# A change to a kernel

A Trainium2 kernel in raw Bass. Each change is traced through the code before it is run; then its result is given, and at the end why.

## The kernel

This version passes the check below. Parts that the changes do not touch are left out, as marked.

~~~python
import concourse.bass as bass
from concourse import mybir
from contextlib import ExitStack
def gnn_stack_kernel(
    nc, x, src, dst, edge_attr, W0, root, gamma, beta, W_l, W_r, att, bias1,
    gW0, gb0, gW1, gb1, gW2, gb2, W3, b3, out,
):
    fp32 = mybir.dt.float32
    bf16 = mybir.dt.bfloat16
    fp32r = mybir.dt.float32r
    i32 = mybir.dt.int32
    ALU = mybir.AluOpType
    ACT = mybir.ActivationFunctionType
    AX = mybir.AxisListType.X
    P = 128
    N, F = x.shape
    E = src.shape[0]
    D = edge_attr.shape[1]
    KS = W0.shape[0]
    T = (N + P - 1) // P
    TF = N // P
    NR = N - TF * P
    J = 4
    S = 8
    SD = 4
    GE = J * P
    NG = -(-E // (GE * S)) * S
    IT = NG // S
    NB = -(-NG * J // P)
    CH = NB * P
# ... lines 31 to 33 left out
    BG = 28
    BC = BG * J
    NBLK = NG // BG
    TG = 7
    NT = T // TG
    TS = 2 * TG
# ... lines 40 to 45 stand in the diff
    spline_tab = nc.dram_tensor("spline_tab", (T * P, F), fp32).ap()
# ... lines 47 to 52 stand in the diff
        def sb(name, shape, dt=fp32):
            return ctx.enter_context(nc.sbuf_tensor(name, shape, dt))
        def pb(name, cols):
            return ctx.enter_context(nc.psum_tensor(name, [P, cols], fp32))
        def sem(name):
            return ctx.enter_context(nc.semaphore(name))
        X = sb("X", [P, T * F])
        H = sb("H", [P, T * F])
        A = sb("A", [P, T * F])
        R = sb("R", [P, T * F])
        Q = sb("Q", [P, T * 3 * F], bf16)
        Xv, Hv, Av, Rv = (a[:, :].rearrange("p (t f) -> p t f", f=F) for a in (X, H, A, R))
        Qv = Q[:, :].rearrange("p (t s f) -> p t s f", s=3, f=F)
        srci = sb("srci", [P, max(CH, (NBLK + 1) * BC)], i32)
        dstf = sb("dstf", [P, CH])
        idx_block = sb("idx_block", [P, 2 * BC], i32)
        gath = sb("gath", [P, S * J * P])
        bounds = sb("bounds", [1, NB * P // J * 2], i32)
        gath_spline = gath[:, :].rearrange("p (s j c) -> p s j c", s=S, j=J)[:, :, :, 0:F]
        gath_gat = gath[:, :].rearrange("p (s j c) -> p s j c", s=S, j=J)
        gath_sum = gath[:, :].bitcast(bf16).rearrange("p (s j c) -> p s j c", s=S, j=J)[:, :, :, 0:3 * F]
        ident = sb("ident", [P, P])
        ones = sb("ones", [P, P])
        iota_row = sb("iota_row", [P, P])
        tile_base = sb("tile_base", [P, T])
        node_no = sb("node_no", [P, T])
# ... lines 79 to 90 left out
        stage = sb("stage", [P, 2 * TG * P])
        hT = sb("hT", [P, 2 * TG * P])
# ... lines 93 to 103 left out
        raw_dst = A[:, 0:NB * P].bitcast(i32).rearrange("p (b e) -> p b e", b=NB)
        raw_src = A[:, NB * P:2 * NB * P].bitcast(i32).rearrange("p (b e) -> p b e", b=NB)
        rawf_dst = A[:, 2 * NB * P:3 * NB * P].rearrange("p (b e) -> p b e", b=NB)
        raw_att = R[:, 0:NB * P * D].rearrange("p (b e) -> p b e", b=NB)
        rawf_src = H[:, 0:NB * P].rearrange("p (b e) -> p b e", b=NB)
# ... lines 109 to 119 stand in the diff
        neg = Q32[:, o:o + GE]
# ... lines 121 to 126 stand in the diff
        gmax = sb("gmax", [P, 1])
        edge_count = sb("edge_count", [P, 4])
# ... lines 129 to 134 left out
        oT = one_hot[:, :]
        oT32 = one_hot[:, :].bitcast(fp32)
# ... lines 137 to 143 stand in the diff
        psCD = pb("psCD", 1024)
        psC, psD = psCD[:, 0:512], psCD[:, 512:1024]
        psE = pb("psE", 1024)
        ps_turned, ps_product = (psA, psB), (psCD, psE)
        loaded_edges = sem("loaded_edges")
# ... lines 149 to 155 left out
        set_t = sem("set_t")
# ... lines 157 to 168 left out
        middle_ready = sem("middle_ready")
        piece_split = sem("piece_split")
# ... lines 171 to 176 stand in the diff
        table_rows = sem("table_rows")
        table_ready = sem("table_ready")
# ... lines 179 to 185 left out
        block_copied = sem("block_copied")
        gathered = [sem(f"gathered{s}") for s in range(S)]
        slot_free = [sem(f"slot_free{s}") for s in range(S)]
# ... lines 189 to 194 left out
        oh_used = [sem(f"oh_used{j}") for j in range(J)]
        zt_ready = sem("zt_ready")
        spline_sum = sem("spline_sum")
        spline_added = sem("spline_added")
# ... lines 199 to 217 left out
        block = ctx.enter_context(nc.Block())
        SPLINE, GAT, GCN, SAGE = 0, 1, 2, 5
# ... lines 220 to 226 left out
        def wait_apart(eng, register, semaphore, target):
            eng.reg_mov(register, target)
            eng.wait_ge(loaded_edges, 16 * 9)
            eng.wait_ge(semaphore, register)
        def group_bounds(eng, i, regs):
            eng.load(regs, bounds[0:1, bass.ds(i * 2 * S, 2 * S)])
        def tiles(eng, regs, s):
# ... lines 234 to 239 stand in the diff
                eng.reg_mov(r, 0)
            return regs
        def shift(eng, regs, value):
            for k in range(len(regs) - 1, 0, -1):
                eng.reg_mov(regs[k], regs[k - 1])
            eng.reg_mov(regs[0], value)
        def ring(v, back, slots, stride, width=None):
            return bass.ds(((v + (slots - back) % slots) & (slots - 1)) * stride, width or stride)
        def this_visit(eng, visit):
            return eng.snap(visit, min_val=1, max_val=NG * T + LAG)
        LAG = 4
# ... lines 251 to 253 left out
        def _(sp):
# ... lines 255 to 264 left out
            sp.dma_start(raw_att[ER:ER + 1, EB, 0:EL * D], ea[full + ER * P * D:E * D].rearrange("(r e) -> r e", r=1)).then_inc(loaded_edges, 16)
            sp.dma_start(Xv[:, 0:TF, :], x[0:TF * P, :].rearrange("(t p) f -> p t f", p=P)).then_inc(loaded_nodes, 16)
            sp.dma_start(Xv[0:NR, TF, :], x[TF * P:N, :]).then_inc(loaded_nodes, 16)
            sp.wait_ge(rows_float, 1)
            sp.dma_start(dst_rows.rearrange("(b r e) -> r b e", b=NB, r=P), rawf_dst).then_inc(rows_stored, 16)
            sp.wait_ge(bounds_ready, 1)
# ... lines 271 to 276 stand in the diff
                        sp.wait_ge(bc_free[s % SD], i * (S // SD) + (s // SD + 1))
                        row = dst_rows[bass.ds(i * (S * GE) + s * GE, GE)]
                        sp.dma_start(dst_bc[:, s % SD, :],
# ... lines 280 to 285 stand in the diff
                sp.dma_start(rows[:, :, a, :], Av).then_inc(table_ready, 16)
            sp.wait_ge(rows_stored, 16)
# ... lines 288 to 290 left out
            def store_pieces(before):
                for c in range(NS):
# ... lines 293 to 301 stand in the diff
            sp.wait_ge(stored, 32)
        @block.gpsimd
        def _(pool):
            nc.gpsimd.memset(ident[:, :], 0.0).then_inc(pool_step, 1)
# ... lines 306 to 310 left out
            nc.gpsimd.iota(node_no[:, :], [[P, T]], base=0, channel_multiplier=1,
                           allow_small_or_imprecise_dtypes=True).then_inc(pool_step, 1)
# ... lines 313 to 345 stand in the diff
                return v.rearrange("(a f) -> a f", a=1).to_broadcast([P, n])
            for k, v in ((GAM, gamma), (BET, beta), (ATT, att), (B1, bias1), (GB, gb0), (GB + 1, gb1), (GB + 2, gb2), (B3, b3)):
# ... lines 348 to 374 left out
            def stage_tiles(parts, first, func=ACT.Copy):
                K = sum(p.shape[2] for p in parts)
# ... lines 377 to 386 left out
            regs = [act.alloc_register(f"act_bound{k}") for k in range(2 * S)]
# ... lines 388 to 391 left out
            def spline_visit():
# ... lines 393 to 396 left out
                nc.scalar.activation(zt, psA[:, ring(v, 1, 2, GE)], ACT.Copy).then_inc(zt_ready, 1)
            with act.Fori(0, IT) as i:
                group_bounds(act, i, regs)
                for s in range(S):
                    with tiles(act, regs, s):
                        spline_visit()
# ... lines 403 to 408 stand in the diff
            node_step(H[:, :], H[:, :], ACT.Exp)
            layernorm_steps()
# ... lines 411 to 429 left out
            with act.Fori(0, IT) as i:
                group_bounds(act, i, regs)
                for s in range(S):
                    with tiles(act, regs, s) as t:
                        gat_visit(t)
# ... lines 435 to 446 stand in the diff
        def _(pe):
            pe.wait_ge(pool_const, 1)
# ... lines 449 to 461 left out
            def product(K, weights, NW, first, parts=1, staged_before=None):
                with pe.Fori(0, NT // 2) as i:
                    for w in range(2):
                        wait_apart(pe, pe_count, staged, i * (2 * parts) + (staged_before + (w + 1) * parts))
                        for k in range(TG):
                            at = w * TG * P + k * K
# ... lines 468 to 480 left out
            def spline_visit(w):
# ... lines 482 to 484 left out
                for k in range(KS // 2):
                    block = psA[:, bass.ds((v & 1) * GE + k * P, P)]
# ... lines 487 to 495 left out
                for k in range(KS // 2):
                    ins = nc.tensor.matmul(psCD[:, ring(v, 1, 2, GE, F)], zt[:, k * P:(k + 1) * P], w_spline[:, k * F:(k + 1) * F],
# ... lines 498 to 500 left out
            with pe.Fori(0, IT) as i:
                group_bounds(pe, i, regs)
                for s in range(S):
                    pe.wait_ge(z_ready, i * S + (s + 1))
                    with tiles(pe, regs, s):
# ... lines 506 to 511 stand in the diff
                nc.tensor.matmul(psC[:, 0:F], ones[:, :], bn[:, n * F:(n + 1) * F], start=True, stop=True).then_inc(bn_sum, 1)
            product(F, w_gat[:, :], 2 * F, G_GAT, staged_before=NT)
# ... lines 514 to 518 left out
            def gat_visit(s):
# ... lines 520 to 526 left out
                for j in range(J):
                    ins = nc.tensor.transpose(psC[:, j * P:(j + 1) * P], pr[:, j * P:(j + 1) * P], ident[:, :])
# ... lines 529 to 534 left out
                for j in range(J):
                    ins = nc.tensor.matmul(psA[:, bass.ds((v & 1) * GE + j * P, P)], gath_gat[:, s, j, :], ident[:, :],
# ... lines 537 to 544 left out
                for j in range(J):
                    o = pe.snap(slots[3], min_val=0, max_val=(S - 1) * J * P)
                    ins = nc.tensor.matmul(psD[:, 0:F], prT[:, j * P:(j + 1) * P], gath[:, bass.ds(o + j * P, F)],
# ... lines 548 to 550 left out
            with pe.Fori(0, IT) as i:
                group_bounds(pe, i, regs)
                for s in range(S):
                    pe.wait_ge(gathered[s], (i + (GAT * IT + 1)) * (16 * J))
                    with tiles(pe, regs, s):
                        gat_visit(s)
# ... lines 557 to 581 stand in the diff
            chain = [0]
            def link(ins):
                chain[0] += 1
                ins.then_inc(link_sem, 1)
                dve.wait_ge(link_sem, chain[0])
# ... lines 587 to 598 left out
            for n in range((2 + D) * NB):
                b = n % NB
                ps = psA[:, (n % 2) * 512:(n % 2) * 512 + P]
                at = slice(b * P, (b + 1) * P)
                dve.wait_ge(set_t, n + 1)
                if n < NB:
                    V.tensor_copy(dstf[:, at], ps).then_inc(set_e, 1)
                elif n < 2 * NB:
                    V.tensor_copy(srci[:, at], ps).then_inc(set_e, 1)
                else:
                    w = min(P, NG * J - b * P)
# ... lines 610 to 615 stand in the diff
            bi = bnd_i[:, :].rearrange("b (g w) -> b g w", w=2)
            V.tensor_reduce(bf[:, :, 0], psB[0:NB, 0:P].rearrange("b (g j) -> b g j", j=J), AX, ALU.min)
# ... lines 618 to 646 left out
            regs = [dve.alloc_register(f"dve_bound{k}") for k in range(2 * S)]
            visit = dve.alloc_register("dve_visit")
            dve.reg_mov(visit, 0)
            def free_slot(s):
# ... lines 651 to 664 stand in the diff
            def spline_visit(t, chunk_col):
                dve.reg_add(visit, visit, 1)
                shift(dve, then, t)
                for j in range(J):
                    dve.wait_ge(oh_used[j], visit)
                    if chunk_col is None:
                        V.tensor_scalar(oh32r[:, j, :], iota_row[:, :], 0.0, None, ALU.mult).then_inc(oh_ready[j], 1)
                    else:
                        V.tensor_scalar(oh32r[:, j, :], iota_row[:, :], tile_base[:, bass.ds(t, 1)],
                                        dstf[:, bass.ds(chunk_col + j, 1)], ALU.add, ALU.is_equal).then_inc(oh_ready[j], 1)
                dve.wait_ge(spline_sum, visit)
                dve.wait_ge(spline_added, visit)
                u = dve.snap(then[2], min_val=0, max_val=T - 1)
                v = this_visit(dve, visit)
# ... lines 679 to 684 stand in the diff
                group_bounds(dve, i, regs)
                for s in range(S):
                    col = i * (S * J) + s * J
# ... lines 688 to 695 left out
                    dve.wait_ge(gathered[s], (i + 1) * (16 * J))
                    V.tensor_tensor(z[:, s % 2, :, :].rearrange("p j (k f) -> p j k f", f=F),
                                    gath_spline[:, s, :, :].unsqueeze(2).to_broadcast([P, J, KS, F]),
                                    hat8.rearrange("p j a b -> p j (a b)").unsqueeze(3).to_broadcast([P, J, KS, F]),
                                    ALU.mult).then_inc(z_ready, 1)
# ... lines 701 to 706 stand in the diff
                give_back(s)
            def product_steps(first, K, evac):
                with dve.Fori(0, NT // 2) as i:
                    for w in range(2):
                        dve.wait_ge(prod_t, i * 2 + (first + w + 3))
                        V.tensor_copy(hT[0:K, w * TG * P:(w + 1) * TG * P], ps_turned[w][0:K, 0:TG * P]).then_inc(prod_te, 1)
# ... lines 713 to 718 stand in the diff
            ask_act(V.tensor_scalar(s2[:, :], cnt[:, :], 1.0, None, ALU.add))
            V.reciprocal(dinv[:, :], s2[:, :])
            link(V.engine_nop())
            link(V.tensor_tensor(Av, Av, over_features(rdeg[:, :]), ALU.mult))
            def root_out(tiles, ps):
                at = Av[:, tiles, :]
# ... lines 725 to 755 left out
            V.memset(den[:, :], 1.0)
            link(V.tensor_reduce(mx[:, :], Hv, AX, ALU.add))
# ... lines 758 to 763 stand in the diff
                V.memset(a[:, :], 0.0)
            V.memset(pr, 0.0)
# ... lines 766 to 826 left out
            adds = dve.alloc_register("dve_adds")
# ... lines 828 to 834 left out
            def add_sum(count, back):
                dve.reg_add(parts, parts, 1)
                u = dve.snap(then[back], min_val=0, max_val=T - 1)
                v = this_visit(dve, count)
                dve.wait_ge(sum16_ready, count)
                dve.wait_ge(sum_added, adds)
                V.tensor_reduce(row_part[:, :], psAB[:, ring(v, SV - 1, SV, 512, 3 * F)].rearrange("p (s f) -> p f s", f=F),
                                AX, ALU.add).then_inc(parts_added, 1)
                dve.wait_ge(parts_added, parts)
# ... lines 844 to 869 stand in the diff
                for s in range(LAG):
                    give_back(s)
            def split_rows(rows, rest, pieces):
                for c in range(NS + 1):
                    if c < NS:
                        dve.wait_ge(high_ready, pieces + (c + 1))
                        V.tensor_tensor(piece(rest, c), piece(rows, c), piece(Qv[:, :, 0, :], c), ALU.subtract).then_inc(rest_ready, 1)
                    if c > 0:
# ... lines 878 to 883 stand in the diff
                def layer_link(ins):
                    count[0] += 1
                    ins.then_inc(layer_sem, 1)
                    dve.wait_ge(layer_sem, layer * LINKS + count[0])
                V.tensor_copy(w_cur[:, :], w_gcn[:, bass.ds(layer * F, F)]).then_inc(w_ready, 1)
# ... lines 889 to 892 left out
                product_steps(layer * NT + G_GCN, F, gcn_out)
                V.engine_nop().then_inc(rows_ready, 1)
# ... lines 895 to 901 stand in the diff
                layer_link(V.engine_nop())
                assert count[0] == LINKS
            link(V.scalar_tensor_tensor(X[:, :], H[:, :], 0.0, X[:, :], ALU.max, ALU.add))
            layernorm_relu().then_inc(rows_ready, 1)
            link(V.engine_nop())
# ... lines 907 to 913 stand in the diff
                at = Xv[:, tiles, :]
                V.tensor_tensor(at, at, ps[:, 0:TG * F].rearrange("p (t f) -> p t f", f=F), ALU.add)
            product_steps(G_SAGE, 2 * F, sage_out)
            V.engine_nop().then_inc(out_ready, 1)
# ... lines 918 to 935 left out
~~~

## The check

Each version is built for the chip and then run in the instruction-level simulator with its race detector on. The run must end, and the outputs must be finite and agree with the reference within bounds. A version can fail by a data race, a semaphore race, a deadlock, NaN or inf, wrong values, a read of memory that it has not written, or a refusal by the build. The simulator fills memory that was never written with NaN and refuses most reads of bytes that still belong to an earlier tile.

## Change 1, to the kernel above

~~~diff
--- before.py
+++ after.py
@@ -40,6 +40,22 @@
     NS = T // TS
     assert NBLK * BG == NG and NBLK % 2 == 0 and 2 * BG % S == 0 and BG > 2 * S
     assert TS * NS == T and NT % 2 == 0 and KS == 2 ** D and D == 3 and 2 * F == P
+    ID = 21
+    DC = ID * S * J
+    DK = -(-DC // P)
+    DB = ID * S // (2 * BG)
+    SCB = DC // NBLK
+    QT = 4
+    QC = QT * P
+    WQ = 10
+    QROWS = P * T
+    UB = 7
+    NU = T // UB
+    UC = UB * QC
+    ZC = 2 * TG * P
+    KI = 3
+    assert DB * 2 * BG == ID * S and SCB * NBLK == DC and IT - ID == 2 * NU and NU * UB == T
+    assert UC % ZC == 0 and KI * IT >= P and (WQ * QROWS + 1) * QC * 4 < 2 ** 28
     BIG = 1.0e30
     EPS = 1e-5
     SLOPE = 0.2
@@ -47,6 +63,8 @@
     gat_tab = nc.dram_tensor("gat_tab", (T * P, 2 * F), fp32).ap()
     sum_tab = nc.dram_tensor("sum_tab", (T * P, 3 * F), bf16).ap()
     dst_rows = nc.dram_tensor("dst_rows", (CH * P,), fp32).ap()
+    dense = nc.dram_tensor("dense", ((WQ * QROWS + 1) * QC, 1), fp32).ap()
+    dense_rows = dense[0:WQ * QROWS * QC, :].rearrange("(q p x) o -> p q (x o)", q=WQ, p=P)
     bounds_dram = nc.dram_tensor("bounds_dram", (NB * P // J * 2,), i32).ap()
     ctx = ExitStack()
     with ctx:
@@ -109,11 +127,13 @@
         wmin = H[:, NB * P:2 * NB * P].rearrange("p (b e) -> p b e", b=NB)
         hat = Q[:, 0:NG * J * D * 4].bitcast(fp32).rearrange("p (c d w) -> p c d w", d=D, w=2)
         z = R[:, 0:2 * J * KS * F].rearrange("p (w j c) -> p w j c", w=2, j=J)
+        key = R[:, T * F - 2 * DK * P:T * F].bitcast(i32).rearrange("p (b e) -> p b e", b=DK)
         o = 2 * J * KS * F
         zt = R[:, o:o + GE]
         o += GE
         hat2 = R[:, o:o + 4 * J].rearrange("p (j a b) -> p j a b", a=2, b=2)
         hat8 = R[:, o + 4 * J:o + 12 * J].rearrange("p (j a b) -> p j a b", a=2, b=4)
+        assert o + 12 * J <= T * F - 2 * DK * P
         Q32 = Q[:, :].bitcast(fp32)
         dst_bc = Q32[:, 0:SD * GE].rearrange("p (s e) -> p s e", s=SD)
         o = SD * GE
@@ -121,6 +141,25 @@
         sT = Q32[:, o + GE:o + 3 * GE]
         o += 3 * GE
         em, pr, prT = (Q32[:, o + k * GE:o + (k + 1) * GE] for k in range(3))
+        o += 3 * GE
+        cell = Q32[:, o:o + DC + SCB].bitcast(i32)
+        o += DC + SCB
+        scr = [Q32[:, o + k * DC:o + (k + 1) * DC] for k in range(4)]
+        o += 4 * DC
+        cell_block = Q32[:, o:o + 2 * SCB].bitcast(i32)
+        count_block = Q32[:, o + 2 * SCB:o + 4 * SCB]
+        assert o + 4 * SCB <= T * 3 * F // 2
+        same_i = hT[:, 0:DK * P].bitcast(i32).rearrange("p (b e) -> p b e", b=DK)
+        same = hT[:, 0:DK * P].rearrange("p (b e) -> p b e", b=DK)
+        twins = hT[:, DK * P:2 * DK * P].rearrange("p (b e) -> p b e", b=DK)
+        twin_weight = hT[:, 2 * DK * P:2 * DK * P + 2 * P]
+        twin_shift = sb("twin_shift", [P, KI * IT])
+        times = sb("times", [P, DC + SCB])
+        dense_f = sb("dense_f", [1, 8])
+        dense_i = sb("dense_i", [1, 8], i32)
+        panel = Q32[:, 0:2 * UC]
+        dense_sum = Q32[0:F, 2 * UC:2 * UC + QC]
+        rows_now = Q32[:, 2 * UC + QC:2 * UC + QC + UB * F]
         floor = sb("floor", [P, 1])
         neg_max = sb("neg_max", [P, 1])
         diff = sb("diff", [P, 1])
@@ -137,7 +176,7 @@
         xr_hi = sb("xr_hi", [P, 2 * F], fp32r)
         xr_lo = sb("xr_lo", [P, 2 * F], fp32r)
         SV = 4
-        oh16 = R[:, 0:SV * GE // 2].bitcast(bf16)
+        hot_gcn, hot_sage = (a[:, 0:SV * GE // 2].bitcast(bf16) for a in (H, R))
         row_part = sb("row_part", [P, F])
         psAB = pb("psAB", 2048)
         psA, psB = psAB[:, 0:1024], psAB[:, 1024:2048]
@@ -171,6 +210,23 @@
         oh16_ready = sem("oh16_ready")
         sum16_ready = sem("sum16_ready")
         sum_added = sem("sum_added")
+        twin_step = sem("twin_step")
+        twins_done = sem("twins_done")
+        count_turned = sem("count_turned")
+        dense_known = sem("dense_known")
+        zero_ready = sem("zero_ready")
+        zeroed = sem("zeroed")
+        dense_clear = sem("dense_clear")
+        cells_ready = sem("cells_ready")
+        cells_copied = sem("cells_copied")
+        scattered = sem("scattered")
+        panel_loaded = sem("panel_loaded")
+        panel_used = sem("panel_used")
+        panel_free = sem("panel_free")
+        panel_moved = sem("panel_moved")
+        panel_turned = sem("panel_turned")
+        panel_added = sem("panel_added")
+        rows_copied = sem("rows_copied")
         parts_added = sem("parts_added")
         bn_ask = sem("bn_ask")
         bn_sum = sem("bn_sum")
@@ -234,6 +290,16 @@
             lo = eng.snap(regs[2 * s], min_val=0, max_val=T - 1)
             hi = eng.snap(regs[2 * s + 1], min_val=1, max_val=T)
             return eng.Fori(lo, hi)
+        def dense_range(eng, name):
+            regs = [eng.alloc_register(f"{name}_dense{k}") for k in range(5)]
+            eng.wait_ge(dense_known, 1)
+            eng.load(regs, dense_i[0:1, 0:5])
+            lo = eng.snap(regs[0], min_val=0, max_val=WQ - 1)
+            mid = eng.snap(regs[1], min_val=0, max_val=WQ)
+            hi = eng.snap(regs[2], min_val=1, max_val=WQ)
+            first = eng.snap(regs[3], min_val=0, max_val=ID)
+            first_block = eng.snap(regs[4], min_val=0, max_val=DB)
+            return lo, mid, hi, first, first_block
         def registers(eng, name, n):
             regs = [eng.alloc_register(f"{name}{k}") for k in range(n)]
             for r in regs:
@@ -271,6 +337,9 @@
             sp.dma_start(bounds_dram.rearrange("(b g) -> b g", b=NB), bnd_i[:, :]).then_inc(bounds_stored, 16)
             sp.wait_ge(bounds_stored, 16)
             sp.dma_start(bounds[:, :], bounds_dram.rearrange("(a g) -> a g", a=1)).then_inc(bounds_loaded, 16)
+            lo, mid, hi, _, _ = dense_range(sp, "sp")
+            zero_count = sp.alloc_register("sp_zero_count")
+            sp.reg_mov(zero_count, 0)
             def dst_pass():
                 with sp.Fori(0, IT) as i:
                     for s in range(S):
@@ -280,6 +349,16 @@
                                      row.rearrange("(a e) -> a e", a=1).to_broadcast([P, GE])).then_inc(bc_ready[s % SD], 16)
             sp.wait_ge(table_rows, 1)
             sp.dma_start(spline_tab.rearrange("(t p) f -> p t f", p=P), Hv).then_inc(table_ready, 16)
+            sp.wait_ge(zero_ready, 1)
+            sp.dma_start(dense[WQ * QROWS * QC:(WQ * QROWS + 1) * QC, :].rearrange("(p x) o -> p (x o)", p=P),
+                         stage[:, 0:QC // P]).then_inc(zeroed, 16)
+            sp.reg_add(zero_count, zero_count, 16)
+            with sp.Fori(lo, hi) as q:
+                for c in range(T * QC // ZC):
+                    sp.dma_start(dense_rows[:, bass.ds(q, 1), c * ZC:(c + 1) * ZC], stage[:, :].unsqueeze(1)).then_inc(zeroed, 16)
+                sp.reg_add(zero_count, zero_count, 16 * (T * QC // ZC))
+            sp.wait_ge(zeroed, zero_count)
+            sp.sem_inc(dense_clear, 1)
             sp.wait_ge(table_rows, 2)
             rows = gat_tab.rearrange("(t p) (a f) -> p t a f", p=P, a=2)
             for a in range(2):
@@ -293,9 +372,27 @@
                     sp.wait_ge(piece_split, before + (c + 1))
                     piece = slice(c * TS, (c + 1) * TS)
                     sp.dma_start(split_rows[:, piece, :], Qrows[:, piece, :]).then_inc(table_ready, 16)
+            sp.wait_ge(scattered, 16 + 16 * DC)
+            panels = sp.alloc_register("sp_panels")
+            sp.reg_mov(panels, 0)
+            def load_panels():
+                with sp.Fori(0, NU) as u:
+                    for a, b in ((lo, mid), (mid, hi)):
+                        with sp.Fori(a, b) as q:
+                            sp.reg_add(panels, panels, 1)
+                            n = sp.snap(panels, min_val=1, max_val=4 * NU * WQ)
+                            sp.wait_ge(panel_used, panels)
+                            sp.sem_inc(panel_free, 1)
+                            sp.dma_start(panel[:, bass.ds((n & 1) * UC, UC)].unsqueeze(1),
+                                         dense_rows[:, bass.ds(q, 1), bass.ds(u * UC, UC)]).then_inc(panel_loaded, 16)
             with sp.Fori(0, 3) as layer:
                 store_pieces(layer * NS)
+                sp.wait_ge(table_ready, layer * (16 * NS) + (48 + 16 * NS))
+                sp.sem_inc(panel_free, 1)
+                load_panels()
             store_pieces(3 * NS)
+            sp.wait_ge(table_ready, 48 + 4 * 16 * NS)
+            load_panels()
             sp.wait_ge(out_ready, 1)
             sp.dma_start(out[0:TF * P, :].rearrange("(t p) f -> p t f", p=P), Xv[:, 0:TF, :]).then_inc(stored, 16)
             sp.dma_start(out[TF * P:N, :], Xv[0:NR, TF, :]).then_inc(stored, 16)
@@ -313,33 +410,73 @@
             pool.wait_ge(pool_step, 5)
             nc.gpsimd.affine_select(out=ident[:, :], in_=ident[:, :], compare_op=ALU.not_equal, fill=1.0,
                                     base=0, pattern=[[-1, P]], channel_multiplier=1).then_inc(pool_const, 1)
-            pool_count = pool.alloc_register("pool_count")
+            pool_count, pool_uses, pool_early, pool_copied, pool_cells, pool_cells_copied = registers(pool, "pool_count", 6)
             def copy_block(half, block):
+                pool.reg_add(pool_copied, pool_copied, 1)
                 nc.gpsimd.tensor_copy(idx_block[:, half * BC:(half + 1) * BC], srci[:, bass.ds(block * BC, BC)]).then_inc(block_copied, 1)
-            def edge_pass(table, dest, before, done, early, tables_stored):
-                wait_apart(pool, pool_count, table_ready, tables_stored)
-                with pool.Fori(0, NBLK // 2) as i:
+            def copy_cells(half, block):
+                pool.reg_add(pool_cells_copied, pool_cells_copied, 2)
+                at = slice(half * SCB, (half + 1) * SCB)
+                nc.gpsimd.tensor_copy(cell_block[:, at], cell[:, bass.ds(block * SCB, SCB)]).then_inc(cells_copied, 1)
+                nc.gpsimd.tensor_copy(count_block[:, at], times[:, bass.ds(block * SCB, SCB)]).then_inc(cells_copied, 1)
+            def scatter(half, n):
+                pool.reg_add(pool_cells, pool_cells, 16)
+                pool.wait_ge(loaded_edges, 16 * 9)
+                pool.wait_ge(cells_copied, pool_cells_copied)
+                pool.wait_ge(scattered, pool_cells)
+                c = half * SCB + n
+                nc.gpsimd.indirect_dma_start(
+                    out=dense, out_offset=bass.IndirectOffsetOnAxis(ap=cell_block[:, c:c + 1], axis=0),
+                    in_=count_block[:, c:c + 1], in_offset=None, compute_op=ALU.add,
+                ).then_inc(scattered, 16)
+            def edge_pass(table, dest, first=0, scatters=False):
+                pool.reg_add(pool_early, pool_early, 1)
+                with pool.Fori(first, NBLK // 2) as i:
                     for h in range(2):
-                        wait_apart(pool, pool_count, block_copied, i * 2 + (before + h + 1))
                         for k in range(BG):
                             s = (h * BG + k) % S
                             if k == S:
                                 copy_block(1 - h, i * 2 + (h + 1))
-                            wait_apart(pool, pool_count, slot_free[s],
-                                       i * (2 * BG // S) + (done + (h * BG + k) // S + 1 + (early if s >= LAG else 0)))
+                                if scatters:
+                                    copy_cells(1 - h, i * 2 + (h + 1))
+                            pool.reg_add(pool_count, pool_uses, (h * BG + k) // S + 1)
+                            if s >= LAG:
+                                pool.reg_add(pool_count, pool_count, pool_early)
+                            pool.wait_ge(loaded_edges, 16 * 9)
+                            pool.wait_ge(block_copied, pool_copied)
+                            pool.wait_ge(slot_free[s], pool_count)
                             for j in range(J):
                                 c = h * BC + k * J + j
                                 nc.gpsimd.indirect_dma_start(
                                     out=dest[:, s, j, :], out_offset=None, in_=table,
                                     in_offset=bass.IndirectOffsetOnAxis(ap=idx_block[:, c:c + 1], axis=0),
                                 ).then_inc(gathered[s], 16)
+                            if scatters:
+                                for n in range(k * SCB // BG, (k + 1) * SCB // BG):
+                                    scatter(h, n)
+                    pool.reg_add(pool_uses, pool_uses, 2 * BG // S)
             pool.wait_ge(list_ready, 1)
             copy_block(0, 0)
-            edge_pass(spline_tab, gath_spline, SPLINE * NBLK, SPLINE * IT, 1, 16)
-            edge_pass(gat_tab, gath_gat, GAT * NBLK, GAT * IT, 2, 48)
+            pool.wait_ge(table_ready, 16)
+            edge_pass(spline_tab, gath_spline)
+            pool.wait_ge(dense_clear, 1)
+            pool.wait_ge(cells_ready, 1)
+            copy_cells(0, 0)
+            pool.wait_ge(cells_copied, 2)
+            nc.gpsimd.indirect_dma_start(
+                out=dense, out_offset=bass.IndirectOffsetOnAxis(ap=cell_block[:, 0:1], axis=0),
+                in_=times[:, DC:DC + 1], in_offset=None, compute_op=ALU.add,
+            ).then_inc(scattered, 16)
+            pool.wait_ge(table_ready, 48)
+            edge_pass(gat_tab, gath_gat, scatters=True)
+            _, _, _, _, first_block = dense_range(pool, "pool")
             with pool.Fori(0, 3) as layer:
-                edge_pass(sum_tab, gath_sum, layer * NBLK + GCN * NBLK, layer * IT + GCN * IT, layer + 3, layer * (16 * NS) + (48 + 16 * NS))
-            edge_pass(sum_tab, gath_sum, SAGE * NBLK, SAGE * IT, 6, 48 + 4 * 16 * NS)
+                copy_block(0, first_block * 2)
+                wait_apart(pool, pool_count, table_ready, layer * (16 * NS) + (48 + 16 * NS))
+                edge_pass(sum_tab, gath_sum, first_block)
+            copy_block(0, first_block * 2)
+            pool.wait_ge(table_ready, 48 + 4 * 16 * NS)
+            edge_pass(sum_tab, gath_sum, first_block)
         @block.scalar
         def _(act):
             def bc(v, n=F):
@@ -403,6 +540,7 @@
             with act.Fori(0, 2):
                 spline_visit()
             node_step(s2[:, :], s2[:, :], ACT.Sqrt)
+            act.wait_ge(dense_clear, 1)
             stage_tiles([Hv], G_ROOT)
             node_step(A[:, :], H[:, :], ACT.Square)
             node_step(bn[:, 3 * F:4 * F], bn[:, 3 * F:4 * F], ACT.Sqrt)
@@ -435,12 +573,36 @@
             with act.Fori(0, LAG) as t:
                 gat_visit(t)
             layernorm_steps()
+            lo, mid, hi, _, _ = dense_range(act, "act")
+            used, turned = registers(act, "act_panels", 2)
+            act.reg_mov(used, 2)
+            act.reg_mov(turned, 1)
+            def move_sums(rows):
+                act.wait_ge(loaded_edges, 16 * 9)
+                act.wait_ge(panel_turned, turned)
+                nc.scalar.activation(dense_sum, dstf[0:F, 0:QC], ACT.Copy, scale=0.0).then_inc(panel_moved, 1)
+                with act.Fori(0, NU) as u:
+                    nc.scalar.activation(rows_now, rows[:, bass.ds(u * (UB * F), UB * F)], ACT.Copy).then_inc(rows_copied, 1)
+                    for a, b in ((lo, mid), (mid, hi)):
+                        with act.Fori(a, b):
+                            act.reg_add(used, used, 1)
+                            act.reg_add(turned, turned, 1)
+                            n = act.snap(used, min_val=1, max_val=4 * NU * WQ + 2)
+                            act.wait_ge(loaded_edges, 16 * 9)
+                            act.wait_ge(panel_used, used)
+                            act.wait_ge(panel_turned, turned)
+                            nc.scalar.activation(dense_sum, psCD[0:F, ring(n, 0, 2, QC)], ACT.Copy).then_inc(panel_moved, 1)
+                act.reg_add(turned, turned, 1)
             with act.Fori(0, 3) as layer:
                 act.wait_ge(layer_in, layer + 2)
                 stage_tiles([Hv], layer * NT + G_GCN, ACT.Relu)
                 split_steps(Rv, Hv, layer, layer * NS)
+                act.wait_ge(table_ready, layer * (16 * NS) + (48 + 16 * NS))
+                move_sums(R)
             layernorm_steps()
             split_steps(Hv, Rv, 3, 3 * NS)
+            act.wait_ge(table_ready, 48 + 4 * 16 * NS)
+            move_sums(H)
             act.wait_ge(layer_in, 6)
             stage_tiles([Av, Hv], G_SAGE)
         @block.tensor
@@ -506,6 +668,12 @@
                         spline_visit(s % 2)
             with pe.Fori(0, 2):
                 spline_visit(0)
+            pe.wait_ge(twins_done, 1)
+            for b in range(DK):
+                if b >= 2:
+                    pe.wait_ge(count_turned, b - 1)
+                nc.tensor.transpose(psB[:, (b % 2) * 512:(b % 2) * 512 + P], twins[:, b, :], ident[:, :]).then_inc(set_t, 1)
+            pe.wait_ge(count_turned, DK)
             product(F, w_root[:, :], F, G_ROOT, staged_before=0)
             for n in range(2):
                 pe.wait_ge(bn_ask, n + 1)
@@ -557,25 +725,59 @@
             with pe.Fori(0, LAG):
                 gat_visit(0)
             pe.reg_mov(visit, 0)
-            def sum_pass(done):
-                with pe.Fori(0, IT) as i:
-                    group_bounds(pe, i, regs)
-                    for s in range(S):
-                        pe.wait_ge(gathered[s], (i + done + 1) * (16 * J))
-                        with tiles(pe, regs, s):
-                            pe.reg_add(visit, visit, 1)
-                            v = this_visit(pe, visit)
-                            pe.wait_ge(oh16_ready, visit)
-                            for j in range(J):
-                                hot = oh16[:, bass.ds((v & (SV - 1)) * GE + j * P, P)]
-                                ins = nc.tensor.matmul(psAB[:, ring(v, 0, SV, 512, 3 * F)], hot, gath_sum[:, s, j, :],
-                                                       start=(j == 0), stop=(j == J - 1))
-                            ins.then_inc(sum16_ready, 1)
+            lo, mid, hi, first, _ = dense_range(pe, "pe")
+            landed, panels, loaded, moved, added, units = registers(pe, "pe_panels", 6)
+            pe.reg_mov(landed, 2 * IT * 16 * J)
+            def sum_groups(hot, i):
+                pe.reg_add(landed, landed, 16 * J)
+                group_bounds(pe, i, regs)
+                for s in range(S):
+                    pe.wait_ge(gathered[s], landed)
+                    with tiles(pe, regs, s):
+                        pe.reg_add(visit, visit, 1)
+                        v = this_visit(pe, visit)
+                        pe.wait_ge(oh16_ready, visit)
+                        for j in range(J):
+                            ins = nc.tensor.matmul(psAB[:, ring(v, 0, SV, 512, 3 * F)],
+                                                   hot[:, bass.ds((v & (SV - 1)) * GE + j * P, P)], gath_sum[:, s, j, :],
+                                                   start=(j == 0), stop=(j == J - 1))
+                        ins.then_inc(sum16_ready, 1)
+            def turn_sums():
+                pe.reg_add(moved, moved, 1)
+                pe.reg_add(added, added, 1)
+                pe.wait_ge(loaded_edges, 16 * 9)
+                pe.wait_ge(panel_moved, moved)
+                pe.wait_ge(panel_added, added)
+                for j in range(QT):
+                    ins = nc.tensor.transpose(psE[:, j * F:(j + 1) * F], dense_sum[:, j * P:(j + 1) * P], ident[0:F, 0:F])
+                ins.then_inc(panel_turned, 1)
+            def dense_sums(a, b):
+                with pe.Fori(a, b):
+                    pe.reg_add(panels, panels, 1)
+                    pe.reg_add(loaded, loaded, 16)
+                    n = pe.snap(panels, min_val=1, max_val=4 * NU * WQ)
+                    pe.wait_ge(loaded_edges, 16 * 9)
+                    pe.wait_ge(rows_copied, units)
+                    pe.wait_ge(panel_loaded, loaded)
+                    for k in range(UB):
+                        ins = nc.tensor.matmul(psCD[0:F, ring(n, 0, 2, QC)], rows_now[:, k * F:(k + 1) * F],
+                                               panel[:, bass.ds((n & 1) * UC + k * QC, QC)], start=(k == 0), stop=(k == UB - 1))
+                    ins.then_inc(panel_used, 1)
+                    turn_sums()
+            def sum_pass(hot):
+                with pe.Fori(first, ID) as i:
+                    sum_groups(hot, i)
+                with pe.Fori(0, NU) as u:
+                    pe.reg_add(units, units, 1)
+                    for w, (a, b) in enumerate(((lo, mid), (mid, hi))):
+                        sum_groups(hot, u * 2 + (ID + w))
+                        dense_sums(a, b)
+                turn_sums()
             with pe.Fori(0, 3) as layer:
                 wait_apart(pe, pe_count, w_ready, layer + 1)
                 product(F, w_cur[:, :], F, layer * NT + G_GCN, staged_before=layer * NT + 2 * NT)
-                sum_pass(layer * IT + GCN * IT)
-            sum_pass(SAGE * IT)
+                sum_pass(hot_gcn)
+            sum_pass(hot_sage)
             product(2 * F, w3[:, :], F, G_SAGE, parts=2, staged_before=5 * NT)
         @block.vector
         def _(dve):
@@ -610,6 +812,14 @@
                     V.tensor_scalar(hat[:, b * P:b * P + w, n // NB - 2, 1], ps[:, 0:w], 0.0, 1.0, ALU.max, ALU.min).then_inc(set_e, 1)
             dve.wait_ge(set_e, (2 + D) * NB)
             V.tensor_copy(srci[:, NBLK * BC:(NBLK + 1) * BC], srci[:, 0:BC]).then_inc(list_ready, 1)
+            V.memset(twins, 0.0)
+            V.memset(times[:, DC:DC + SCB], 0.0)
+            V.memset(twin_weight[:, 0:P], 1.0)
+            V.memset(twin_weight[:, P:2 * P], 257.0)
+            V.memset(twin_shift[:, 0:1], -1.0)
+            V.memset(twin_shift[:, 1:P], 0.0)
+            V.memset(twin_shift[:, P:KI * IT], -1.0)
+            V.memset(stage[:, :], 0.0).then_inc(zero_ready, 1)
             link(V.tensor_scalar(hat[:, :, :, 0], hat[:, :, :, 1], -1.0, 1.0, ALU.mult, ALU.add))
             dve.wait_ge(set_t, (2 + D) * NB + 2)
             bf = bnd_f[:, :].rearrange("b (g w) -> b g w", w=2)
@@ -651,14 +861,38 @@
                 V.engine_nop().then_inc(slot_free[s], 1)
             dve.wait_ge(loaded_nodes, 32)
             layernorm_relu().then_inc(table_rows, 1)
+            link(V.engine_nop())
+            link(V.tensor_scalar(key[:, :, 0:P], raw_dst[:, 0:DK, :], 14, None, ALU.logical_shift_left))
+            link(V.tensor_tensor(key[:, :, 0:P], key[:, :, 0:P], raw_src[:, 0:DK, :], ALU.bitwise_or))
+            V.tensor_copy(key[:, :, P:2 * P], key[:, :, 0:P])
             dve.wait_ge(rows_stored, 16)
             link(V.memset(A[:, :], 0.0))
             dve.wait_ge(bounds_loaded, 16)
+            tile_range = bounds[0:1, 0:2 * ID * S].rearrange("a (g w) -> a g w", w=2)
+            df, di = (lambda k, n=1: dense_f[:, k:k + n]), (lambda k, n=1: dense_i[:, k:k + n])
+            V.tensor_reduce(di(0), tile_range[:, :, 0], AX, ALU.min)
+            link(V.tensor_reduce(di(1), tile_range[:, :, 1], AX, ALU.max))
+            link(V.tensor_scalar(di(1), di(1), QT - 1, None, ALU.add))
+            link(V.tensor_scalar(di(0, 2), di(0, 2), 2, None, ALU.arith_shift_right))
+            link(V.tensor_copy(df(0, 2), di(0, 2)))
+            link(V.tensor_scalar(df(2), df(1), float(WQ - 1), None, ALU.is_le))
+            link(V.scalar_tensor_tensor(df(3), df(0), -float(WQ - 1), df(2), ALU.add, ALU.mult))
+            link(V.scalar_tensor_tensor(df(4), df(1), -float(WQ), df(2), ALU.add, ALU.mult))
+            link(V.tensor_scalar(df(3), df(3), float(WQ - 1), None, ALU.add))
+            link(V.tensor_scalar(df(4), df(4), float(WQ), None, ALU.add))
+            V.tensor_copy(di(0), df(3))
+            V.tensor_copy(di(2), df(4))
+            link(V.tensor_tensor(di(1), df(3), df(4), ALU.add))
+            V.tensor_scalar(di(3), df(2), float(ID), None, ALU.mult)
+            V.tensor_scalar(di(4), df(2), float(DB), None, ALU.mult)
+            V.tensor_scalar(di(1), di(1), 1, None, ALU.arith_shift_right).then_inc(dense_known, 1)
+            for semaphore in [panel_used] * 2 + [panel_added, panel_turned]:
+                V.engine_nop().then_inc(semaphore, 1)
             V.memset(edge_count[:, :], 0.0)
             V.tensor_copy(ones_r[:, :], ones[:, 0:2])
             for a in (psA, psCD, psE):
                 V.memset(a[:, :], 0.0)
-            for semaphore in oh_used + [spline_sum, spline_added]:
+            for semaphore in oh_used + [spline_sum, spline_added, twin_step]:
                 V.engine_nop().then_inc(semaphore, 1)
             V.engine_nop().then_inc(visits_init, 1)
             then = registers(dve, "dve_tile", 5)
@@ -679,6 +913,19 @@
                 o_t, c_t = Av[:, bass.ds(u, 1), :], cnt[:, bass.ds(u, 1)]
                 V.tensor_tensor(o_t, o_t, psCD[:, ring(v, 2, 2, GE, F)].unsqueeze(1), ALU.add)
                 V.tensor_tensor(c_t, c_t, edge_count[:, ring(v, 2, 4, 1)], ALU.add).then_inc(spline_added, 1)
+            def twin_steps(i, s):
+                for n in range(s * 3 * KI // S, (s + 1) * 3 * KI // S):
+                    k = i * KI + n // 3
+                    dve.wait_ge(twin_step, i * (3 * KI) + (n + 1))
+                    if n % 3 == 0:
+                        V.tensor_tensor(same_i, key[:, :, 0:P], key[:, :, bass.ds(k & (P - 1), P)],
+                                        ALU.bitwise_xor).then_inc(twin_step, 1)
+                    elif n % 3 == 1:
+                        V.scalar_tensor_tensor(same, same_i, twin_shift[:, bass.ds(k, 1)],
+                                               twin_weight[:, bass.ds(k & (P - 1), P)].unsqueeze(1).to_broadcast([P, DK, P]),
+                                               ALU.is_equal, ALU.mult).then_inc(twin_step, 1)
+                    else:
+                        V.tensor_tensor(twins, twins, same, ALU.add).then_inc(twin_step, 1)
             def give_back(s):
                 free_slot((s - LAG) % S)
             with dve.Fori(0, IT) as i:
@@ -701,6 +948,7 @@
                     with tiles(dve, regs, s) as t:
                         spline_visit(t, col)
                     give_back(s)
+                    twin_steps(i, s)
             with dve.Fori(0, 2) as t:
                 spline_visit(t, None)
             for s in range(LAG):
@@ -713,6 +961,14 @@
                     for w in range(2):
                         dve.wait_ge(prod_m, i * 2 + (first + w + 1))
                         evac(bass.ds(i * (2 * TG) + w * TG, TG), ps_product[w])
+            dve.wait_ge(twin_step, 3 * KI * IT + 1)
+            link(V.tensor_scalar(same, twins, 1.0, None, ALU.add))
+            link(V.scalar_tensor_tensor(twins, twins, 256.0, same, ALU.is_lt, ALU.mult))
+            V.engine_nop().then_inc(twins_done, 1)
+            for b in range(DK):
+                w = min(P, DC - b * P)
+                dve.wait_ge(set_t, (2 + D) * NB + 4 + b)
+                V.tensor_copy(times[:, b * P:b * P + w], psB[:, (b % 2) * 512:(b % 2) * 512 + w]).then_inc(count_turned, 1)
             link(V.engine_nop())
             link(V.tensor_scalar(s1[:, :], cnt[:, :], 1.0, None, ALU.max))
             V.reciprocal(rdeg[:, :], s1[:, :])
@@ -758,6 +1014,28 @@
             ask_act(V.engine_nop())
             link(V.tensor_tensor(R[:, :], R[:, :], H[:, :], ALU.subtract))
             link(V.tensor_tensor(Xv, Xv, over_tiles(vec(B1)), ALU.add))
+            t0, t1, t2, t3 = scr
+            u0, u1, u2 = (a.bitcast(i32) for a in (t0, t1, t2))
+            src_d, dst_d = srci[:, 0:DC], dstf[:, 0:DC]
+            link(V.tensor_scalar(t3, dst_d, float((WQ - 1) * QC), None, ALU.is_lt))
+            V.memset(cell[:, DC:DC + SCB], 0)
+            link(V.tensor_tensor(times[:, 0:DC], times[:, 0:DC], t3, ALU.mult))
+            V.tensor_copy(u0, dst_d)
+            V.tensor_scalar(u1, src_d, 7, None, ALU.arith_shift_right)
+            link(V.tensor_scalar(t3, times[:, 0:DC], 0.0, None, ALU.is_gt))
+            link(V.tensor_scalar(u2, u0, 9, None, ALU.arith_shift_right))
+            link(V.scalar_tensor_tensor(t1, u2, float(QROWS), u1, ALU.mult, ALU.add))
+            link(V.tensor_scalar(u2, src_d, P - 1, None, ALU.bitwise_and))
+            link(V.scalar_tensor_tensor(t1, u2, float(T), t1, ALU.mult, ALU.add))
+            link(V.tensor_scalar(u2, u0, QC - 1, None, ALU.bitwise_and))
+            link(V.tensor_copy(t0, u2))
+            link(V.scalar_tensor_tensor(t1, t1, -float(WQ * QROWS), t3, ALU.add, ALU.mult))
+            link(V.tensor_scalar(u2, t1, float(WQ * QROWS), None, ALU.add))
+            link(V.tensor_scalar(t0, t0, node_no[:, 0:1], None, ALU.subtract))
+            link(V.tensor_tensor(t0, t0, t3, ALU.mult))
+            link(V.tensor_scalar(u1, t0, node_no[:, 0:1], None, ALU.add))
+            link(V.tensor_scalar(u2, u2, 9, None, ALU.logical_shift_left))
+            V.tensor_tensor(cell[:, 0:DC], u2, u1, ALU.bitwise_or).then_inc(cells_ready, 1)
             dve.wait_ge(table_ready, 48)
             V.memset(neg, -BIG)
             for a in (psA, psB, psCD):
@@ -844,26 +1122,49 @@
                 V.tensor_tensor(Av[:, bass.ds(u, 1), :], Av[:, bass.ds(u, 1), :], row_part[:, :].unsqueeze(1),
                                 ALU.add).then_inc(sum_added, 1)
                 dve.reg_add(adds, adds, 1)
-            def sum_pass():
+            lo, mid, hi, first, _ = dense_range(dve, "dve")
+            turned, quad = registers(dve, "dve_panels", 2)
+            dve.reg_mov(turned, 1)
+            def sum_groups(hot, i):
+                group_bounds(dve, i, regs)
+                for s in range(S):
+                    col = i * (S * J) + s * J
+                    with tiles(dve, regs, s) as t:
+                        dve.reg_add(visit, visit, 1)
+                        shift(dve, then, t)
+                        v = this_visit(dve, visit)
+                        V.scalar_tensor_tensor(hot[:, ring(v, 0, SV, GE)].rearrange("p (j n) -> p j n", j=J),
+                                               iota_row[:, :].unsqueeze(1).to_broadcast([P, J, P]),
+                                               tile_base[:, bass.ds(t, 1)],
+                                               dstf[:, bass.ds(col, J)].unsqueeze(2).to_broadcast([P, J, P]),
+                                               ALU.add, ALU.is_equal).then_inc(oh16_ready, 1)
+                        add_sum(visit, SV - 1)
+                    give_back(s)
+            def add_dense():
+                dve.reg_add(turned, turned, 1)
+                q = dve.snap(quad, min_val=0, max_val=WQ - 1)
+                at = Av[:, bass.ds(q * QT, QT), :]
+                dve.wait_ge(loaded_edges, 16 * 9)
+                dve.wait_ge(panel_turned, turned)
+                dve.wait_ge(sum_added, adds)
+                V.tensor_tensor(at, at, psE[:, 0:QT * F].rearrange("p (t f) -> p t f", f=F),
+                                ALU.add).then_inc(sum_added, 1)
+                V.engine_nop().then_inc(panel_added, 1)
+                dve.reg_add(adds, adds, 1)
+            def sum_pass(hot):
                 V.memset(psAB[:, :].rearrange("p (w c) -> p w c", w=SV)[:, :, 0:3 * F], 0.0).then_inc(sum_added, 1)
                 dve.reg_add(adds, adds, 1)
                 for r in then:
                     dve.reg_mov(r, 0)
-                with dve.Fori(0, IT) as i:
-                    group_bounds(dve, i, regs)
-                    for s in range(S):
-                        col = i * (S * J) + s * J
-                        with tiles(dve, regs, s) as t:
-                            dve.reg_add(visit, visit, 1)
-                            shift(dve, then, t)
-                            v = this_visit(dve, visit)
-                            V.scalar_tensor_tensor(oh16[:, ring(v, 0, SV, GE)].rearrange("p (j n) -> p j n", j=J),
-                                                   iota_row[:, :].unsqueeze(1).to_broadcast([P, J, P]),
-                                                   tile_base[:, bass.ds(t, 1)],
-                                                   dstf[:, bass.ds(col, J)].unsqueeze(2).to_broadcast([P, J, P]),
-                                                   ALU.add, ALU.is_equal).then_inc(oh16_ready, 1)
-                            add_sum(visit, SV - 1)
-                        give_back(s)
+                with dve.Fori(first, ID) as i:
+                    sum_groups(hot, i)
+                with dve.Fori(0, NU) as u:
+                    for w, (a, b) in enumerate(((lo, mid), (mid, hi))):
+                        sum_groups(hot, u * 2 + (ID + w))
+                        with dve.Fori(a, b) as q:
+                            add_dense()
+                            dve.reg_mov(quad, q)
+                add_dense()
                 for k in range(SV - 1):
                     dve.reg_add(late, visit, k + 1)
                     add_sum(late, SV - 2 - k)
@@ -878,6 +1179,7 @@
                         dve.wait_ge(middle_ready, pieces + c)
                         V.tensor_tensor(piece(Qv[:, :, 2, :], c - 1), piece(rest, c - 1), piece(Qv[:, :, 1, :], c - 1),
                                         ALU.subtract).then_inc(piece_split, 1)
+            dve.wait_ge(scattered, 16 + 16 * DC)
             LINKS = 5
             with dve.Fori(0, 3) as layer:
                 count = [0]
@@ -895,7 +1197,7 @@
                 layer_link(V.engine_nop())
                 layer_link(V.tensor_copy(A[:, :], R[:, :]))
                 split_rows(Rv, Hv, layer * NS)
-                sum_pass()
+                sum_pass(hot_gcn)
                 layer_link(V.engine_nop())
                 layer_link(V.tensor_tensor(Av, Av, over_features(dinv[:, :]), ALU.mult))
                 V.tensor_tensor(Hv, Av, over_tiles(vecs[:, bass.ds(layer * F + GB * F, F)]), ALU.add).then_inc(layer_in, 1)
@@ -907,7 +1209,7 @@
             split_rows(Hv, Rv, 3 * NS)
             V.tensor_tensor(Xv, Xv, over_tiles(vec(B3)), ALU.add)
             link(V.memset(A[:, :], 0.0))
-            sum_pass()
+            sum_pass(hot_sage)
             link(V.engine_nop())
             V.tensor_tensor(Av, Av, over_features(rdeg[:, :]), ALU.mult).then_inc(layer_in, 1)
             def sage_out(tiles, ps):
~~~

### Trace

1. Hunks, in order.
   - Constants: ID, DC, DK, DB, SCB, QT, QC, WQ, QROWS, UB, NU, UC, ZC, KI.
   - DRAM `dense`.
   - `key` in the tail of R. In Q: `cell`, `scr`, `cell_block`, `count_block`, `panel`, `dense_sum`, `rows_now`. In hT: `same`, `twins`, `twin_weight`. New SBUF: `twin_shift`, `times`, `dense_f`, `dense_i`.
   - `oh16` becomes `hot_gcn` (H) and `hot_sage` (R).
   - Seventeen semaphores, and `dense_range`.
   - sp: zeroing and `load_panels`.
   - pool: register-counted `edge_pass`, scatters, later start block.
   - act: `dense_clear` wait and `move_sums`.
   - pe: twin transposes into psB, dense matmuls into psCD, turns into psE.
   - dve: twin counting, range, cells, `add_dense`, shortened sum passes.

2. Sizes. With F=64, IT = 3.5·NBLK. The asserts KI·IT ≥ 128, IT-21 = 2T/7 and the 2^28 bound fit NBLK=14, IT=49, T=98. Then DC=672, DK=6, SCB=48, DB=3, NU=14, UC=3584, ZC=1792. Q32 has 98·192/2 = 9408 words. The cell chain ends at 5120+720+2688+192 = 8720, and panel use ends at 7168+512+448 = 8128. hT holds 768+768+256 = 1792, exactly its width. In R, z/zt/hats end at 4656 and `key` starts at 4736. SBUF growth is about 3.5 KB; the full total cannot be formed.

3. Does `key` read live ids? `raw_dst` and `raw_src` sit in A. The key operations run before `link(V.memset(A[:, :], 0.0))`. `layernorm_relu` precedes them, but the row store from A may still be in flight there, since `rows_stored` is awaited only afterwards. A layernorm writing A would already race in the passing code. The `raw_att` columns 4736..4992 were consumed before `set_e` completed. This closes.

4. Twin arithmetic. For rotation k=1..127 the XOR is compared with 0. Element e meets e+k with weight 1 when not wrapped and 257 when wrapped. An earlier twin therefore drives `twins` to at least 257 and `is_lt 256` zeroes it; a first twin keeps 1 plus its later twins (at most 128). k=0 and k=128..146 compare with -1 and match nothing. `twin_step` starts at 1, each step waits i·9+n+1, and the last wait is 442 = 3·147+1. Closed.

5. Transposes into psB. pe waits `count_turned` b-1 before reusing a bank, and DK before `product`. dve waits `set_t` at (2+D)·NB+4+b, which implies three earlier extra increments. Two are implied by the printed wait; the third is in left-out lines and is not decided here.

6. Cells. The row is (dst>>9)·12544 + (src&127)·98 + (src>>7), below 125440, exact in fp32. Zero-weight edges become row 125440, column p. The final shift and OR are bitwise on int32. Are indices unique within one scatter? Duplicates in a column are sent to the dump row at distinct columns p, so yes; the Trainium skill's DMA page warns that repeated destinations lose accumulates. Across scatters, `pool.wait_ge(scattered, pool_cells)` starts at 16 after the priming scatter and rises by 16, so each one waits for all before it. Total 16+16·672 matches sp and dve.

7. `copy_cells` at k==8 writes half 1-h. By then scatters of the current half have been issued, and the first of them waited for the previous block's last, so no scatter still reads it. The last copy takes block 14, inside the 720 columns.

8. Zeroing. sp clears the dump row and quads lo..hi from `stage`, waits 16+448·(hi-lo), then raises `dense_clear`. act waits for it before `stage_tiles`, and pool before scattering. If hi ≤ 9, every cell lands in a cleared quad. If the flag is 0, only quad 9 is cleared, while cells of dst<4608 land in uncleared quads 0..8. Those are never loaded by `load_panels`, but the accumulate would read unwritten DRAM. Which branch the inputs take is not printed. WQ sized to the limit suggests the fitting branch is intended.

9. Range: hi≤9 gives lo, hi, first=21, first_block=3; otherwise 9, 10, 0, 0. `dense_known` is on the last write of `di(1)`, after the other four on the same in-order engine. sp issues the bounds DMA before blocking in `dense_range`, so dve's `bounds_loaded` wait is met.

10. Pool slot counts. `pool_uses` grows 7 per iteration, as 2·28/8; `pool_early` is 1..6 as the old constants. A shortened pass runs i=3..6, groups 168..391, matching pe's and dve's i=21..48. pe's `landed` starts at 2·49·64 and adds 64 each group of eight, matching `gathered`. The explicit `copy_block(0, first_block*2)` rewrites half 0 after its earlier copy was awaited by later gathers and its old readers had freed their slots. Closed.

11. Panel handshake. `panel_used` starts at 2. sp's third load waits 3, i.e. matmul 1, whose slot 1 it reuses. act's first move waits 3 and reads psCD slot 3&1=1, where matmul n=1 wrote. Turn 1 waits `panel_moved` 1, the zero write, and `panel_added` 1, the init. Move 1 waits `panel_turned` 2, turn 1. Matmul 3 follows turn 2, which waited for move 1, so psCD slot 1 is free. With n panels a pass has n+1 moves, turns and adds; act's closing `reg_add` makes the next zero write wait n+2. No cycle: each item needs only the preceding one.

12. Which quad does dve add? The turn lags by one; `quad` is set after each `add_dense`, so the first adds zeros and the closing call adds the last quad. `at` covers tiles q·4..q·4+3, matching psE's four blocks. `sum_added` and `adds` chain it with `add_sum`.

13. Q reuse. Panels overwrite split rows only after `table_ready` reaches 48+16·NS·(layer+1), awaited on both sp and act. `rows_now` is rewritten after act's `panel_used` wait for the unit's last matmul. The next split begins after `layer_in`, which follows dve's last `panel_turned` wait. dve holds until `scattered` completes before Q is split over `cell_block`.

14. H as one-hots: the rest pieces that they overwrite were read by act before `middle_ready`, which dve has awaited, and by dve itself in instructions that its later `middle_ready` waits cover, through act's `rest_ready` waits. R stays intact for `move_sums(R)`; in the last pass the roles swap with H. psCD and psE are free of product reads, since pe's first visit waits `oh16_ready`, issued after the evacuation. Would padded node rows hurt? Their counts are zero, and they matter only if NaN or inf; their filling is in left-out lines.

15. Operands: GpSimd touches no PSUM, each dense matmul fills one 512-word bank, and the turn uses `ident[0:F, 0:F]` for 64 partitions. Register pressure grows on pe and dve; the Trainium skill does not say the limit.

16. Weighing: no certain fault on printed lines. The riskiest new access is the accumulate into `dense`, closed by `pool.wait_ge(dense_clear, 1)` and the chained `scattered` waits when the range fits. Residual doubt lies in the unfitting branch and in unseen counts. The forecast is a pass.

Verdict before the run: it passes the check (chance of passing: 71 in 100).

### Result

The version failed with a semaphore race.

~~~text
SemaphoreRace: PE (I-9388) waits for semaphore $136 panel_loaded >= 16, which can be met by SP (I-377) (incremented it to 16) and also by SP (I-377) (incremented it to 32): on hardware the wait may pass after either.
~~~

## Trying a fix

PE waits for `panel_loaded` at 16, the first value of its register `loaded` in `dense_sums`. SP raises that semaphore with one DMA instruction in `load_panels`, I-377, once per loop turn. `panel_used` starts at 2, so SP's waits for 1 and 2 pass at once and loads 1 and 2 are in flight together. Each adds 16 in shares from several DMA engines, so shares of load 2 can complete PE's count before panel 1 has landed. The line that sets it off is `.then_inc(panel_loaded, 16)` under a wait that orders only the reuse of a half. Each increment must come after those that the previous PE wait counts. SP can wait for its own load before issuing the next; two semaphores would need a choice by the register-held parity of `n`. The scatters already use such a chain, and `zeroed` is awaited only at its full total.

~~~diff
--- before.py
+++ after.py
@@ -376,4 +376,6 @@
             panels = sp.alloc_register("sp_panels")
             sp.reg_mov(panels, 0)
+            panels_landed = sp.alloc_register("sp_panels_landed")
+            sp.reg_mov(panels_landed, 0)
             def load_panels():
                 with sp.Fori(0, NU) as u:
@@ -381,4 +383,5 @@
                         with sp.Fori(a, b) as q:
                             sp.reg_add(panels, panels, 1)
+                            sp.reg_add(panels_landed, panels_landed, 16)
                             n = sp.snap(panels, min_val=1, max_val=4 * NU * WQ)
                             sp.wait_ge(panel_used, panels)
@@ -386,4 +389,6 @@
                             sp.dma_start(panel[:, bass.ds((n & 1) * UC, UC)].unsqueeze(1),
                                          dense_rows[:, bass.ds(q, 1), bass.ds(u * UC, UC)]).then_inc(panel_loaded, 16)
+                            sp.wait_ge(panel_loaded, panels_landed)
+                            sp.sem_inc(panel_free, 1)
             with sp.Fori(0, 3) as layer:
                 store_pieces(layer * NS)
~~~

SP's n-th load is awaited at 16·n before load n+1 is issued, so the later increment follows everything that PE's wait at 16·n counts. The wait depends only on a DMA already issued, so it adds no cycle, and SP can still fill one half while PE reads the other. The count runs on across layers as PE's does. One more SP register and more increments of the unawaited `panel_free` are small risks; a fault hidden later in the passes is the larger one. Chance of passing: 77 in 100.

The patched version deadlocked.

~~~text
DeadlockException: Deadlock detected!
simulate(): machine quiescent with 5 timeline(s) still parked — deadlock:
  Core 0: PE waits for PL, PL waits for SP, SP waits for PE.
  The program has branches, so an instruction said to be still to come may never run.
  Core 0: PE is stuck at I-18432 (FusedRegOps, just after kernel.py:288): gathered0 (Sem156) is 8064 and must be >= 8128. PL I-3199 (DMACopy, kernel.py:455) adds 16 on each pass of its loop, and PL is stuck in that loop at I-17966; 55 more instructions would add to it.
  Core 0: PL is stuck at I-17966 (FusedRegOps, just after kernel.py:421): table_ready (Sem147) is 160 and must be >= 272. SP I-316 (DMACopy, kernel.py:374) adds 16 on each pass of its loop, and SP is stuck in that loop at I-394; 13 more instructions would add to it.
[cut]
~~~

### A second try, on top of the first

The `panel_loaded` race is gone; a deadlock that it hid now shows. `gathered0` at 8064 is 6272 + 28·64, so PL gave the shortened layer 0 its 28 groups and waits for layer 1's `table_ready` of 272. PE asks for 8128, a 29th group. SP waits for PE, likely on `panel_used` in layer 0, so PE is likely still in that pass. Only `Fori(first, ID)` can add a group: with `first` = 21 = `ID` it is empty, and the count fits a loop whose body runs once before its end test. The change's empty loop sets it off. A repair must keep every loop non-empty: group 21 joins the first loop on PE and DVE, and the last unit drops its second group. The same slip can repeat a quad when `mid` equals `lo`; `hi` becomes at least `lo` + 2. The other branch repeats only quad 9, all zeros.

~~~diff
--- before.py
+++ after.py
@@ -771,11 +771,13 @@
                     turn_sums()
             def sum_pass(hot):
-                with pe.Fori(first, ID) as i:
+                with pe.Fori(first, ID + 1) as i:
                     sum_groups(hot, i)
-                with pe.Fori(0, NU) as u:
-                    pe.reg_add(units, units, 1)
-                    for w, (a, b) in enumerate(((lo, mid), (mid, hi))):
-                        sum_groups(hot, u * 2 + (ID + w))
-                        dense_sums(a, b)
+                for start, stop in ((0, NU - 1), (NU - 1, NU)):
+                    with pe.Fori(start, stop) as u:
+                        pe.reg_add(units, units, 1)
+                        for w, (a, b) in enumerate(((lo, mid), (mid, hi))):
+                            if w == 0 or stop < NU:
+                                sum_groups(hot, u * 2 + (ID + 1 + w))
+                            dense_sums(a, b)
                 turn_sums()
             with pe.Fori(0, 3) as layer:
@@ -881,4 +883,5 @@
             link(V.tensor_scalar(di(0, 2), di(0, 2), 2, None, ALU.arith_shift_right))
             link(V.tensor_copy(df(0, 2), di(0, 2)))
+            link(V.scalar_tensor_tensor(df(1), df(0), 2.0, df(1), ALU.add, ALU.max))
             link(V.tensor_scalar(df(2), df(1), float(WQ - 1), None, ALU.is_le))
             link(V.scalar_tensor_tensor(df(3), df(0), -float(WQ - 1), df(2), ALU.add, ALU.mult))
@@ -1162,12 +1165,14 @@
                 for r in then:
                     dve.reg_mov(r, 0)
-                with dve.Fori(first, ID) as i:
+                with dve.Fori(first, ID + 1) as i:
                     sum_groups(hot, i)
-                with dve.Fori(0, NU) as u:
-                    for w, (a, b) in enumerate(((lo, mid), (mid, hi))):
-                        sum_groups(hot, u * 2 + (ID + w))
-                        with dve.Fori(a, b) as q:
-                            add_dense()
-                            dve.reg_mov(quad, q)
+                for start, stop in ((0, NU - 1), (NU - 1, NU)):
+                    with dve.Fori(start, stop) as u:
+                        for w, (a, b) in enumerate(((lo, mid), (mid, hi))):
+                            if w == 0 or stop < NU:
+                                sum_groups(hot, u * 2 + (ID + 1 + w))
+                            with dve.Fori(a, b) as q:
+                                add_dense()
+                                dve.reg_mov(quad, q)
                 add_dense()
                 for k in range(SV - 1):
~~~

With `first` at 21 a pass now has 1 + 26 + 1 = 28 groups, and with `first` at 0 it has 22 + 27 = 49, on PE and DVE alike, as many as PL gathers. Units, panels and turns keep their counts on all engines. The widened range is also the one that SP clears. Risks are the inference about empty loops, the larger unrolled code, and values or races that no run has yet reached. Chance of passing: 70 in 100.

The patched version passed the check.

The run confirms both repairs together, in the simulator and not on a chip. It cures the faults but gives up overlap between two panel loads. The `hi` hunk was not tested alone. In try 1, "one DMA instruction" is wrong: `for a, b in ((lo, mid), (mid, hi))` emits two in each call of `load_panels`, which is called at two places; I-377 is the one that the message names. In try 2, "must keep every loop non-empty" is too wide: at `lo` = `mid` = 9 the first range stays empty. That loops run once is inferred.

## Why change 1 failed

Rule, from the Trainium skill's DMA page: two DMAs in flight must not share a semaphore when a waiter waits for only the first's count. A later increment is safe if it is ordered after the wait, or after the increments that the wait counted. The old gathers kept this: a slot's next four loads waited for `slot_free[s]`.

The second rule concerns counts. A loop whose bounds come from registers may be empty, and a count that takes zero trips for granted holds only if the loop tests before its body. The runs fit a body that runs once even when start equals stop; no printed line defines the loop. The old `Fori(0, IT)` could not be empty.

On a chip harm is possible (not run). Each of up to 16 DMA engines posts its own +1, so a fast engine's second +1 can stand in for a slow engine's first, and pe multiplies stale panel bytes.

The trace in hindsight. Step 11 checked slot reuse and cycles but left out `panel_loaded`. It noted "sp's third load waits 3" without drawing the consequence that loads 1 and 2 need no wait between them. Step 16 then found no certain fault, although all the lines of this one are printed. The scatters of step 6 wait for every earlier one before issuing, which was the pattern to compare with.

Steps 9 and 10 gave `first` as 21 and matched i=21..48 on pe and dve with pool's groups. They took `Fori(21, 21)` for no trip without asking, so the surplus group stayed hidden. The "No cycle" of step 11 looked only at the panel counts; the run after try 1 shows PE waiting for PL, PL for SP and SP for PE. Pool's shortened pass in the second run also settles which branch step 8 left open: the range fitted, and its worry about uncleared quads did not arise for these inputs.

To carry over. When a change double-buffers DMA loads in a loop on one semaphore, count how many may be in flight before the waiter's first target. If more than one can be, a wait for only the earlier load's share is unsafe. When loop bounds come from registers, recount the trips for start equal to stop, and do not assume that the body is skipped.
